# A change to a kernel

A Trainium2 kernel in raw Bass. Each change is traced through the code before it is run; then its result is given, and at the end why.

## The inputs

From the reference program:

~~~python
kernel_name = 'mk_vit_tower_cls_d4_tok_img1024_r4_8cb123'
~~~

The reference program's inputs, by name, type and shape:

~~~text
x: float32 [32, 3, 64, 64]
cls_tok: float32 [1, 1, 256]
L0_tok_W: float32 [256, 768]
L0_tok_b: float32 [256]
L0_tok_pos_emb: float32 [16, 256]
L0_attn_W_q: float32 [256, 256]
L0_attn_W_k: float32 [256, 256]
L0_attn_W_v: float32 [256, 256]
L0_ffn_Wr: float32 [8, 256]
L0_ffn_Wqkv: float32 [8, 256, 384]
L0_ffn_Wo: float32 [8, 128, 256]
L1_attn_W_in: float32 [1024, 256]
L1_attn_conv_w: float32 [512, 1, 4]
L1_attn_conv_b: float32 [512]
L1_attn_A_log: float32 [512, 16]
L1_attn_D: float32 [512]
L1_attn_W_out: float32 [256, 512]
L1_ffn_W1: float32 [8, 256, 1024]
L1_ffn_b1: float32 [8, 1024]
L1_ffn_W2: float32 [8, 1024, 256]
L1_ffn_b2: float32 [8, 256]
L1_ffn_Wr: float32 [256, 8]
L1_ffn_br: float32 [8]
L2_attn_w_down_q: float32 [128, 256]
L2_attn_w_down_kv: float32 [128, 256]
L2_attn_w_up_q: float32 [1024, 128]
L2_attn_w_up_k: float32 [1024, 128]
L2_attn_w_up_v: float32 [1024, 128]
L2_attn_w_out: float32 [256, 1024]
L2_attn_ln_scale: float32 [256]
L2_attn_ln_bias: float32 [256]
L2_ffn_gate_w: float32 [8, 256]
L2_ffn_w1: float32 [8, 256, 1408]
L2_ffn_w2: float32 [8, 1408, 256]
L2_ffn_w3: float32 [8, 256, 1408]
L3_attn_Wq: float32 [256, 256]
L3_attn_Wk: float32 [256, 128]
L3_attn_Wv: float32 [256, 128]
L3_attn_Wo: float32 [256, 256]
L3_attn_lambda_q1: float32 [8]
L3_attn_lambda_k1: float32 [8]
L3_attn_lambda_q2: float32 [8]
L3_attn_lambda_k2: float32 [8]
L3_attn_rms_w: float32 [16]
L3_ffn_W: float32 [32, 256, 256]
L3_ffn_b: float32 [32, 256]
L3_ffn_ids: int32 [8]
L3_ffn_weights: float32 [8]
~~~

## The kernel

This version passes the check below. Parts that the changes do not touch are left out, as marked.

~~~python
from contextlib import ExitStack
import numpy as np
import concourse.bass as bass
from concourse import mybir
F32 = mybir.dt.float32
I32 = mybir.dt.int32
F32R = mybir.dt.float32r
ALU = mybir.AluOpType
ACT = mybir.ActivationFunctionType
AX = mybir.AxisListType
BATCH = 32
SEQ = 17
# ... lines 13 to 51 left out
QUADS = BATCH // 4
SLOT = 32
# ... lines 54 to 57 left out
def constants():
# ... lines 59 to 61 left out
    parts["ident"] = np.eye(128)
# ... lines 63 to 104 left out
def build(nc, dram, out, stop=99):
    CONST, const_np = constants()
    ctx = ExitStack()
    with ctx:
# ... lines 109 to 148 left out
        with nc.sbuf_tensor("ring", [128, 4 * PIECE], F32) as RING:
            with nc.sbuf_tensor("bc", [128, HEAD + TAIL], F32) as BC:
# ... lines 151 to 153 left out
        PS = ctx.enter_context(nc.psum_tensor("PS", [128, 8, 512], F32))
# ... lines 155 to 169 left out
        ident = const("ident")
# ... lines 171 to 177 left out
        (qk0, v0, sm0, p0, pt0, mx0, sum0), _ = carve(
            BC, 0, [(4, TOK), (TILES, D), (TILES, ROWS), (TILES, ROWS), (TILES, ROWS), (TILES,), (2 * TILES,)])
        (sg, sel, t8a, t8b, m8, r8), f0a = carve(
            RING, ADAPT * KD * D, [(TOK,), (2, TOK), (TOK,), (TOK,), (2, BATCH), (BATCH,)])
        assert f0a <= 4 * PIECE
        (G, xg, poh, qkv, prod, GT, avt, av, xp, rt), f0b = carve(
            BC, 0, [(TILES, 2 * E0 * GROUP), (KD, 2 * E0 * BATCH), (2 * E0, BATCH), (4, 450), (512,),
                    (4, TOK), (4, 128), (4, 128), (4, D), (6, 256)])
        assert f0b <= HEAD + TAIL - 14544, f0b
        PAIR = [2 * n * TOK for n in STEPPED]
        (cv, xc, delta, bx, sres, hs_ring, st0, st1), mend = carve(
            BC, 0, [(INNER, TOK), (INNER, TOK), (INNER, TOK), (INNER, TOK), (INNER, TOK), (RINGS, TOK), (PAIR[0],), (PAIR[1],)])
        assert mend <= HEAD + TAIL, mend
        (xpad,), _ = carve(BC, mend - PAIR[1], [(INNER, BATCH * (SEQ + 3))])
        (bx_flat,), _ = carve(BC, 3 * INNER * TOK, [(INNER * TOK,)])
        stepped = [v.rearrange("p (n t) -> p n t", t=TOK) for v in (st0, st1)]
        half_ident = misc[:, 0:128]
        taps = w_tmp[:, :, :].rearrange("p a b -> p (a b)")
        flat_in = w_in[:, :, :].rearrange("p a b -> p (a b)")
        (act_f1,), end = carve(flat_in, 0, [(3, TOK)])
        assert end <= KD * 8 * 128
        (act_f2, sil), end = carve(flat_in, 0, [(3, HALF), (3, HALF)])
        assert end <= KD * 8 * 128
        (hi1, h1), end = carve(BCR, 0, [(RING1, W1C), (SLOTS1 * 2, TOK)])
        assert end <= HEAD
        (rwb1,), end = carve(BC, end, [(E1, TOK)])
        assert end <= HEAD
        (lo1, xs1), end = carve(RINGR, 0, [(RING1, W1C), (2 * KD, TOK)])
        assert end <= 4 * PIECE
        (raw1,), _ = carve(RING, 0, [(RING1, W1C)])
        (hi2, h2, xs2), end = carve(BCR, 0, [(RING2, W2C), (SLOTS2 * 2, TOK), (2 * KD, TOK)])
        assert end <= HEAD + TAIL
        (lo2,), end = carve(RINGR, 0, [(RING2, W2C)])
        (raw2,), _ = carve(RING, 0, [(RING2, W2C)])
        rwT = w_out[:, :, :].rearrange("p a b -> p (a b)")[:, 0:TOK]
        xn_flat = xn[:, :, :].rearrange("p a b -> p (a b)")
        scaled = xn_flat[:, 0:2 * TOK].rearrange("p (s d t) -> p s d t", s=2, d=KD)
        (rwb2,), end = carve(RING, RING2 * W2C, [(E2 - 1, TOK)])
        assert end <= 4 * PIECE
        rwb2 = [rwb2[:, e, :] for e in range(E2 - 1)]
        rwb2.append(xn_flat[:, TOK:2 * TOK])
        (w_dq, w_dkv, w_uq, w_uk, w_uv, w_o2), end = carve(
            BC, HEAD, [(KD, 128), (KD, 128), (8, 128), (8, 128), (1024,), (8, D)])
        assert end == HEAD + TAIL
        (q2, k2, v2, rt2), a2end = carve(BC, 0, [(8, TOK), (8, TOK), (TILES, H2 * DH2), (8, TOK)])
        (cT,), a2b = carve(BC, a2end, [(2, TOK)])
        assert a2b <= HEAD, a2b
        (yn, gT), _ = carve(BC, a2end - 8 * TOK, [(TILES, D), (KD, TOK)])
        (sm2, p2, pt2, oT2), end = carve(
            BC, a2end - 8 * TOK, [(3, 4 * ROWS), (4, 4 * ROWS), (2, 4 * ROWS), (2 * 8, ROWS)])
        assert end <= HEAD, end
        o2b, _ = carve(misc, 0, [(4,)] * 5)
        A3 = 15744
        assert RING2 * W2C + SLOTS2 * 2 * TOK + 2 * KD * TOK <= A3
        (q3, xTp, vz3, pd3, w_q3, w_q3r, w_k3, w_k3r, w_v3), end = carve(
            BC, A3, [(KD, BATCH * SLOT), (KD, BATCH * SLOT), (QUADS, 4 * 48), (2, H3 * SLOT), (KD, D), (KD, D),
                     (KD, D), (KD, D), (KD, 128)])
        assert end <= HEAD + TAIL, end
        zero3, _ = carve(BC, A3, [(2 * KD * BATCH * SLOT + QUADS * 192 + 2 * H3 * SLOT,)])
        ZEROED = (20, 24, 28, 32)
        ZERO = zero3[0].shape[1] // len(ZEROED)
        (kx3, sm3, p3, pt3, ac3, sq3, aT3), end = carve(
            BC, 0, [(KD, 4, TOK), (3, TOK), (3, TOK), (2, H3 * SLOT), (4, HALF), (4, HALF), (KD, TOK)])
        (mx3, rs3, root3, rec3), end = carve(BC, end, [(3, 2 * H3), (3, 2 * H3), (HALF // 2,), (HALF // 2,)])
        assert end <= A3, end
        (rt3, k3), _ = carve(RING, 0, [(4, TOK), (KD, TOK)])
        (rsc, rtmp, rv2, rsel, rw, rt5), _ = carve(
            LATE, 0, [(TILES, 8), (TILES, 8), (TILES, 8), (2 * TILES, 8), (TILES, 8), (TILES, 12)])
        def bc(ap, dims):
            return ap.broadcast_to(dims)
        def four(ap, n):
            return ap.rearrange("p (a b) -> p a b", a=4)[:, :, 0:n]
        def half(a, s):
            return a[:, HALF * s:HALF * (s + 1)]
        def both(bank):
            return PS[:, bank:bank + 2, 0:HALF]
        def across(bank):
            return PS[:, bank:bank + 2, :].rearrange("p b n -> p (b n)")[:, 0:TOK]
        def halves(ap):
            return ap.rearrange("p (s t) -> p s t", s=2)
        def as_f32(ap):
# ... lines 259 to 264 stand in the diff
        def nth_bn(L, i=0):
            return TILES * MEASURED.index(L) + i + 1
        def nth_T(L, i=0):
            return TILES * FED.index(L) + i + 1
        SUMS = ["f0", "m", "f1", "f2", "a3"]
        def nth_sum(L, i=0):
            return TILES * SUMS.index(L) + i + 1
        def down1_over(engine, q):
            if q % F1C == F1C - 1:
                engine.wait_ge(sem("moe_y"), 2 * (q // F1C + 1))
            else:
                engine.wait_ge(sem("moe_dn"), q + 1 - (q + 1) // F1C)
        def down2_over(engine, q):
            if q % F2C == F2C - 1:
                engine.wait_ge(sem("moe_y"), 2 * (E1 + q // F2C + 1))
            else:
                engine.wait_ge(sem("moe_dn"), C1 - E1 + q + 1 - (q + 1) // F2C)
        def sums(dd, s):
            return PS[:, ACC + 2 * s + dd, 0:HALF]
        def row_at(bank, i):
            return PS[0:E1, bank, HALF + ROWS * (i % 2):HALF + ROWS * (i % 2) + N[i]]
        block = ctx.enter_context(nc.Block())
        @block.sync
        def _(sp):
            loads = {}
            def load(dst, name, s, src=None):
                loads[s] = loads.get(s, 0) + 16
                sp.dma_start(dst, dram[name] if src is None else src).then_inc(sem(s), 16)
            def spread_weights(E, stage, rows):
                row = nc.dram_tensor(f"weight_row_{stage}", (E, TOK), F32).ap()
                sp.wait_ge(sem("moe_rwT"), 3 * stage)
                sp.dma_start(row, rwT[0:E, :]).then_inc(sem("st_row"), 16)
                sp.wait_ge(sem("st_row"), 16 * stage)
                for e in range(E):
                    load(rows[e], None, "ld_rw" if e else "ld_rw0", bc(row[e:e + 1, :], [128, TOK]))
            load(cst[:, :], "consts", "ld_const")
            load(pos[0:2 * SEQ, :], "pos", "ld_tok")
            load(patch, "patches", "ld_tok")
            load(w_tok, "w_tok", "ld_tok")
            load(w_qkv0, "w_qkv0", "ld_qkv0")
            load(ids[0:1, :], "ids", "ld_ids")
            load(w_adp[:, :], "w_adp", "ld_adp")
            load(w_acol[0:ADAPT, :], "w_acol", "ld_adp")
            load(w_r0[:, :, :], "w_r0", "ld_f0")
            load(w_cat, "w_cat", "ld_f0")
            load(w_o0, "w_o0", "ld_f0")
            sp.wait_ge(sem("ld_ids"), 16)
            for a in range(ADAPT):
                r = sp.value_load(ids[0:1, a:a + 1], min_val=0, max_val=31)
                sp.dma_start(raw[:, a, :], dram["w_all"][bass.ds(r, 1), :, :].rearrange("a p n -> p (a n)")).then_inc(sem("ld_raw"), 16)
                sp.dma_start(b_adp[a:a + 1, :], dram["b_all"][bass.ds(r, 1), :]).then_inc(sem("ld_badp"), 16)
            load(w_in[:, :, :], "w_in", "ld_m")
            load(w_out[:, :, :], "w_out", "ld_m")
            load(m_small[:, :, :], "m_small", "ld_m")
            load(w_r1[:, :, :], "w_r1", "ld_f1")
            load(w_br[0:1, :], "w_br", "ld_f1")
            load(w_b1[:, :, :], "w_b1", "ld_f1")
            load(w_b2[0:E1, :], "w_b2", "ld_f1")
            load(w_gate[:, :, :], "w_gate", "ld_f1")
            load(w_ln[:, :, :], "w_ln", "ld_f1")
            load(w_o3[:, :, :], "w_o3", "ld_a3")
            load(w_lam[:, :, :], "w_lam", "ld_a3")
            load(w_rms[:, :], "w_rms", "ld_a3")
            if stop >= 4:
                sp.wait_ge(sem("eff"), 1)
                sp.wait_ge(sem("f0_done"), 1)
                for g in range(C1 // LOADED):
                    q = LOADED * g
                    if q >= RING1:
                        down1_over(sp, q - RING1 + LOADED - 1)
                    load(raw1[:, q % RING1:q % RING1 + LOADED, :].rearrange("p a b -> p (a b)"), None,
                         f"ld_g{g % 4}", dram["ws_1"][g])
                    if g == RING1 // LOADED - 1:
                        spread_weights(E1, 1, [rwb1[:, e, :] for e in range(E1)])
                    if g == 7 and stop >= 5:
                        for name, dst in (("w_dq", w_dq), ("w_dkv", w_dkv), ("w_uq", w_uq), ("w_uk", w_uk),
                                          ("w_uv", w_uv), ("w_o2", w_o2)):
                            load(dst, name, "ld_a2")
            if stop >= 6:
                for g in range(C2 // LOADED):
                    q = LOADED * g
                    if g == 0:
                        sp.wait_ge(sem("moe_y"), 2 * E1)
                    if g == RING2 // LOADED and stop >= 7:
                        sp.wait_ge(sem("a2_done"), 1)
                        for name, dst in (("w_q3", w_q3), ("w_q3r", w_q3r), ("w_k3", w_k3), ("w_k3r", w_k3r),
                                          ("w_v3", w_v3)):
                            load(dst, name, "ld_a3")
                    if q >= RING2:
                        down2_over(sp, q - RING2 + LOADED - 1)
                    load(raw2[:, q % RING2:q % RING2 + LOADED, :].rearrange("p a b -> p (a b)"), None,
                         f"ld_g{g % 3}", dram["ws_2"][g])
                    if g == RING2 // LOADED:
                        spread_weights(E2, 2, rwb2)
            if stop < 8:
                for s, n in loads.items():
                    sp.wait_ge(sem(s), n)
                sp.wait_ge(sem("ld_badp"), 128)
                sp.wait_ge(sem("eff"), 2)
                sp.wait_ge(sem("ld_raw"), 128)
            for i in range(TILES):
                sp.wait_ge(sem("done"), i + 1)
                sp.dma_start(out[T0[i]:T0[i] + N[i], :], h[:N[i], i, :]).then_inc(sem("stored"), 16)
            sp.wait_ge(sem("stored"), 16 * TILES)
        @block.tensor
# ... lines 370 to 376 stand in the diff
                        pe.wait_ge(sem("norm_xT"), nth_T(L, i - 2))
                    src = yn if L == "n2b" else xn
                    for c in range(KD):
                        last = nc.tensor.transpose(PS[:, i % 2, 128 * c:128 * c + N[i]],
                                                   src[:N[i], i, 128 * c:128 * (c + 1)], ident[:N[i], :N[i]])
                    last.then_inc(sem("norm_tr"), 1)
                pe.wait_ge(sem("norm_xT"), nth_T(L, TILES - 1))
            pe.wait_ge(sem("ld_tok"), 48)
            pe.wait_ge(sem("ld_const"), 16)
            for i in range(TILES):
                o = PS[:N[i], i, 0:D]
                for c in range(PK):
                    mm(o, patch[:, c, T0[i]:T0[i] + N[i]], w_tok[:, c, :], c == 0, False)
                mm(o, const("spread")[0:2 * SEQ, 0:N[i]], pos[0:2 * SEQ, :], False, True).then_inc(sem("t_ps"), 1)
            if stop >= 1:
                norm_T("n0")
                pe.wait_ge(sem("ld_qkv0"), 16)
                for j in range(4):
                    for s in range(2):
                        for c in range(KD):
                            last = mm(PS[:, 2 * j + s, 0:HALF], w_qkv0[:, j // 2, c, 128 * (j % 2):128 * (j % 2) + 128],
                                      half(xT[:, c, :], s), c == 0, c == KD - 1)
                    last.then_inc(sem("a0_qk"), 1)
                for i in range(TILES):
                    if i == 0:
                        pe.wait_ge(sem("a0_q_sb"), 1)
                    if i == 2:
                        pe.wait_ge(sem("a0_k_sb"), 1)
                    if i == 4:
                        pe.wait_ge(sem("a0_q_sb"), 2)
                    for c in range(KD):
                        last = mm(PS[:N[i], i, 0:D], xT[:, c, T0[i]:T0[i] + N[i]], w_qkv0[:, 2, c, :],
                                  c == 0, c == KD - 1)
                    last.then_inc(sem("a0_v"), 1)
                pe.wait_ge(sem("a0_k_sb"), 2)
                for i in range(TILES):
                    pe.wait_ge(sem("a0_v_sb"), i + 1)
                    r = slice(T0[i], T0[i] + N[i])
                    for c in range(KD):
                        last = mm(PS[:N[i], i, 0:N[i]], qk0[:, c, r], qk0[:, 2 + c, r], c == 0, c == KD - 1)
                    last.then_inc(sem("a0_s"), 1)
                def probs_T(i):
                    pe.wait_ge(sem("a0_p"), i + 1)
                    nc.tensor.transpose(PS[:N[i], i, 128:128 + N[i]], p0[:N[i], i, 0:N[i]],
                                        ident[:N[i], :N[i]]).then_inc(sem("a0_t"), 1)
                def mix(i):
                    pe.wait_ge(sem("a0_pt"), i + 1)
                    mm(PS[:N[i], i, 256:512], pt0[:N[i], i, 0:N[i]], v0[:N[i], i, :]).then_inc(sem("a0_o"), 1)
                probs_T(0)
                for i in range(1, TILES):
                    probs_T(i)
                    mix(i - 1)
                mix(TILES - 1)
            if stop >= 2:
                norm_T("n0f")
                pe.wait_ge(sem("ld_f0"), 48)
                for s in range(2):
# ... lines 434 to 439 stand in the diff
                        last = nc.tensor.transpose(PS[:N[i], 4, (2 * i + k) * E0:(2 * i + k + 1) * E0],
                                                   sel[0:E0, k, T0[i]:T0[i] + N[i]], ident[0:E0, 0:E0])
                last.then_inc(sem("f0_selT"), 1)
                for i in range(TILES):
                    pe.wait_ge(sem("f0_G"), i + 1)
                    if i >= 2:
                        pe.wait_ge(sem("f0_xg"), i - 1)
                    w = 2 * E0 * WIDTH[i]
                    b = 5 + i % 2
                    for c in range(KD):
                        mm(PS[:, b, 112 * c:112 * c + w], xn[:N[i], i, 128 * c:128 * c + 128], G[:N[i], i, 0:w])
                    mm(PS[0:SEQ, b, 224:224 + w], const("place")[:N[i], :], G[:N[i], i, 0:w]).then_inc(sem("f0_g"), 1)
                pe.wait_ge(sem("f0_xg"), TILES)
                for gk in range(4):
                    g, k = gk // 2, gk % 2
                    rows = lambda e4: slice(32 * e4, 32 * e4 + 32)
                    slots = lambda e: slice((k * E0 + e) * BATCH, (k * E0 + e + 1) * BATCH)
                    for c in range(KD):
                        for e4 in range(4):
                            e = 4 * g + e4
                            mm(PS[rows(e4), gk, 0:QKVW], xg[:, c, slots(e)], w_cat[:, c, e, :], c == 0, c == KD - 1)
                    for e4 in range(4):
# ... lines 462 to 467 stand in the diff
                last.then_inc(sem("f0_avt"), 1)
                pe.wait_ge(sem("f0_avt_sb"), 1)
                for gk in range(4):
                    for e4 in range(4):
                        last = mm(PS[32 * e4:32 * e4 + 32, gk, 0:D], avt[:, gk, 32 * e4:32 * e4 + 32],
                                  w_o0[:, 4 * (gk // 2) + e4, :])
                    last.then_inc(sem("f0_x"), 1)
                pe.wait_ge(sem("f0_xp"), 4)
                pe.wait_ge(sem("f0_GT"), 4)
                for i in range(TILES):
                    b = 5 + i % 3
                    if i >= 3:
                        pe.wait_ge(sem("sum_h"), nth_sum("f0", i - 3))
                    for gk in range(4):
                        last = mm(PS[:N[i], b, 0:D], GT[:, gk, T0[i]:T0[i] + N[i]], xp[:, gk, :], gk == 0, gk == 3)
                    last.then_inc(sem("sum_ps"), 1)
            if stop >= 3:
                norm_T("n1")
                pe.wait_ge(sem("ld_m"), 48)
                def project_in(m, b):
                    for s in range(2):
                        for c in range(KD):
                            last = mm(PS[:, b + s, 0:HALF], w_in[:, c, 128 * m:128 * m + 128], half(xT[:, c, :], s),
                                      c == 0, c == KD - 1)
                    last.then_inc(sem("m_x"), 1)
                for m in range(INNER):
                    project_in(m, 2 * m)
                pe.wait_ge(sem("m_in"), 4)
                pe.wait_ge(sem("m_taps"), 1)
                for s in range(2):
                    rows = xpad[:, INNER - 1, :].rearrange("p (b t) -> p b t", b=BATCH)[:, 16 * s:16 * s + 16, :]
                    for k in range(4):
                        last = mm(PS[:, 2 + s, 0:HALF].rearrange("p (b t) -> p b t", t=SEQ),
                                  taps[:, 128 * k:128 * k + 128], rows[:, :, k:k + SEQ], k == 0, k == 3)
                last.then_inc(sem("m_conv3"), 1)
                project_in(4, 4)
                project_in(5, 6)
                for m in (6, 7):
                    pe.wait_ge(sem("m_res"), m - 5)
                    project_in(m, 4 + 2 * (m % 2))
                def plane_sum(c, plane, n):
                    for s in range(2):
                        last = mm(PS[:, 4 + 2 * (c % 2) + s, 0:HALF], half_ident, half(plane, s), n == 0, n == STATE - 1)
                    return last
                def scanned_sums(c, planes, shift=0):
                    for n in planes:
                        k = SCAN0[c] + n
                        if n == 0 and c < 2:
                            pe.wait_ge(sem("m_res"), 3 + c)
                        if n == 0 and c >= 2:
                            pe.wait_ge(sem("m_t1"), c - 1)
                        pe.wait_ge(sem("m_hs"), k + 1)
                        plane_sum(c, hs_ring[:, k % RINGS, :], n + shift).then_inc(sem("m_sum"), 1)
                def stepped_sums(c, first):
                    g = c // 2
                    pe.wait_ge(sem("m_hp"), g + 1)
                    for n in range(STEPPED[g]):
                        last = plane_sum(c, stepped[g][:, 2 * n + c % 2, :], first + n)
                    if c < INNER - 1:
                        last.then_inc(sem("m_y_ps"), 1)
                def project_out(c, tiles):
                    for i in tiles:
                        o = PS[:N[i], 4 + i // 2, D * (i % 2):D * (i % 2) + D] if i < 4 else PS[:N[i], 0, 0:D]
                        last = nc.tensor.matmul(o, cv[:, c, T0[i]:T0[i] + N[i]], w_out[:, c, :], start=c == 0 and i % 2 == 0,
                                                stop=c == INNER - 1, skip_group_check=True)
                        if c == INNER - 1:
                            last.then_inc(sem("sum_ps"), 1)
                scanned_sums(0, range(SCANNED[0]))
                scanned_sums(1, range(SCANNED[1]))
                stepped_sums(0, SCANNED[0])
                stepped_sums(1, SCANNED[1])
                scanned_sums(2, range(SCANNED[2]))
                scanned_sums(3, range(6))
                stepped_sums(2, SCANNED[2])
                stepped_sums(3, 6)
                scanned_sums(3, range(6, 9), STEPPED[1])
                pe.wait_ge(sem("m_t1"), 3)
                pe.wait_ge(sem("m_y"), 2)
                project_out(0, range(4))
                project_out(1, range(4))
# ... lines 548 to 554 left out
            def weight_row(E, tiles, banks):
                for i, b in zip(tiles, banks):
                    last = nc.tensor.transpose(row_at(b, i)[0:E], rw[:N[i], i, 0:E], ident[:N[i], :N[i]])
                return last
            def back(stage):
                for i in range(TILES):
                    if i == 4:
                        pe.wait_ge(sem("moe_ev"), 2 * stage - 1)
                    if stage == 1:
                        mm(PS[:N[i], i, 0:D], rwT[0:E1, T0[i]:T0[i] + N[i]], w_b2[0:E1, :])
                for i in range(TILES):
                    pe.wait_ge(sem("moe_ev"), 2 * stage - (1 if T0[i] + N[i] <= HALF else 0))
                    for dd in range(KD):
                        last = nc.tensor.matmul(PS[:N[i], i, 128 * dd:128 * dd + 128], xT[:, dd, T0[i]:T0[i] + N[i]], ident,
                                                start=stage == 2 and dd == 0, stop=True, skip_group_check=True)
                    last.then_inc(sem("sum_ps"), 1)
            def down(C, chunks, offset, w, hidden):
                for s in range(2):
                    if C % chunks == 0 and offset + C // chunks >= 1:
                        pe.wait_ge(sem("moe_acc"), 2 * (offset + C // chunks - 1) + s + 1)
                    for dd in range(KD):
                        for a, b in PARTS:
                            last = mm(sums(dd, s), w[b][:, 128 * dd:128 * dd + 128], half(hidden[a], s),
# ... lines 578 to 582 left out
            if stop >= 4:
                norm_T("n1f")
                pe.wait_ge(sem("ld_f1"), 96)
                for i in range(TILES):
                    for c in range(KD):
                        mm(PS[:N[i], 7, 8 * i:8 * i + 8], xT[:, c, T0[i]:T0[i] + N[i]], w_r1[:, c, :], c == 0, False)
                    last = mm(PS[:N[i], 7, 8 * i:8 * i + 8], const("one")[0:1, :N[i]], w_br[0:1, :], False, True)
                last.then_inc(sem("moe_sc"), 1)
                def up1(C):
# ... lines 592 to 595 left out
                    for s in range(2):
                        for k in range(KD):
                            for a, b in PARTS:
                                last = mm(PS[:, 2 * (C % 2) + s, 0:HALF], w[a][:, k, :], half(xs1[:, KD * b + k, :], s),
# ... lines 600 to 618 left out
            if stop >= 5:
                norm_T("n2b")
                pe.wait_ge(sem("ld_a2"), 96)
                for j, w in enumerate((w_dq, w_dkv)):
                    for s in range(2):
                        for c in range(KD):
                            last = mm(PS[:, 2 + 2 * j + s, 0:HALF], w[:, c, :], half(gT[:, c, :], s), c == 0, c == KD - 1)
                    last.then_inc(sem("a2_c"), 1)
                pe.wait_ge(sem("a2_c_sb"), 2)
                def values2(n):
# ... lines 629 to 631 left out
                    mm(PS[:N[i], 6 + g, :], cT[:, 1, T0[i]:T0[i] + N[i]], w_uv[:, 512 * g:512 * g + 512])\
                        .then_inc(sem("a2_v"), 1)
                for n in range(16):
# ... lines 635 to 638 left out
                    for eo in range(2):
                        last = mm(PS[:, 2 * (n % 3) + eo, 0:HALF], (w_uq, w_uk)[j][:, 2 * pp + eo, :], half(cT[:, j, :], s))
# ... lines 641 to 647 left out
                def scores2(u):
# ... lines 649 to 652 left out
                    for eo in range(2):
                        for b in range(4):
                            w = slice(32 * b, 32 * b + 32)
                            last = mm(PS[:N[i], b, 0:N[i]], q2[w, 2 * g + eo, r], k2[w, 2 * g + eo, r], eo == 0, eo == 1)
                    last.then_inc(sem("u_s"), 1)
                def probs2(u):
# ... lines 659 to 662 left out
                    for hh in range(4):
                        last = nc.tensor.transpose(PS[:N[i], 4 + u % 2, 128 * hh:128 * hh + N[i]],
                                                   p2[:N[i], u % 4, ROWS * hh:ROWS * hh + N[i]], ident[:N[i], :N[i]])
                    last.then_inc(sem("u_t"), 1)
                def mix2(u):
# ... lines 668 to 671 left out
                    for hh in range(4):
                        q = DH2 * (hh % 2)
                        last = mm(PS[q:q + DH2, 6, 128 * (hh // 2):128 * (hh // 2) + N[i]],
# ... lines 675 to 677 left out
                def project2(i):
# ... lines 679 to 681 left out
                    for c in range(8):
                        last = mm(PS[:N[i], 7, 0:D], oT2[:, 8 * (i % 2) + c, 0:N[i]], w_o2[:, c, :], c == 0, c == 7)
# ... lines 684 to 693 left out
            if stop >= 6:
                norm_T("n2f")
                pe.wait_ge(sem("ld_f1"), 96)
                for i in range(TILES):
                    for c in range(KD):
                        last = mm(PS[:N[i], 7, 8 * i:8 * i + E2], xT[:, c, T0[i]:T0[i] + N[i]], w_gate[:, c, :],
                                  c == 0, c == KD - 1)
                last.then_inc(sem("moe_sc"), 1)
                def up2(C, s):
# ... lines 703 to 707 left out
                    for j in range(2):
                        w = [v[:, C % RING2, KD * 128 * j:KD * 128 * (j + 1)].rearrange("p (k m) -> p k m", k=KD)
                             for v in (hi2, lo2)]
                        for k in range(KD):
                            for a, b in PARTS:
                                last = mm(PS[:, 2 * (u % 2) + j, 0:HALF], w[a][:, k, :], half(xs2[:, KD * b + k, :], s),
                                          k == 0 and a == b, k == KD - 1 and a == LO)
                    if u == 8:
                        pe.wait_ge(sem("moe_rw"), 2)
                    if 8 <= u <= 10:
                        tiles = range(2 * (u - 8), min(2 * (u - 7), TILES))
                        last = weight_row(E2, tiles, [2 * (u % 2)] * 2)
                    last.then_inc(sem("f2_z"), 1)
                def down2(C):
                    pe.wait_ge(sem("f2_h"), 2 * (C + 1))
                    down(C, F2C, E1, [v[:, C % RING2, 2 * KD * 128:W2C] for v in (hi2, lo2)],
                         [h2[:, 2 * (C % SLOTS2) + a, :] for a in (HI, LO)])
                pe.wait_ge(sem("moe_x"), 2)
                pe.wait_ge(sem("moe_rs"), 2)
                for C in range(C2 + LAG2):
                    if C < C2:
                        up2(C, 0)
                        up2(C, 1)
                    if C >= LAG2:
                        down2(C - LAG2)
                back(2)
            if stop >= 7:
                norm_T("n3")
                pe.wait_ge(sem("ld_a3"), 128)
                pe.wait_ge(sem("a3_zero"), len(ZEROED))
                for i in range(QUADS):
                    for c in range(KD):
                        last = mm(PS[:, 6 + i // 4, 128 * (i % 4):128 * (i % 4) + 128],
                                  xTp[:, c, 128 * i:128 * i + 128], w_v3[:, c, :], c == 0, c == KD - 1)
                    if i % 4 == 3:
                        last.then_inc(sem("a3_v"), 1)
                for n in range(8):
                    w = ((w_k3, w_k3r), (w_q3, w_q3r))[n // 4][n % 2][:, :, 128 * (n // 2 % 2):128 * (n // 2 % 2) + 128]
                    if n >= 3:
                        pe.wait_ge(sem("a3_rope"), n - 2)
                    for s in range(2):
                        for c in range(KD):
                            last = mm(PS[:, 2 * (n % 3) + s, 0:HALF].rearrange("p (b t) -> p b t", t=SEQ), w[:, c, :],
                                      xTp[:, c, 512 * s:512 * s + 512].rearrange("p (b t) -> p b t", t=SLOT)[:, :, 0:SEQ],
                                      c == 0, c == KD - 1)
                    last.then_inc(sem("a3_pj"), 1)
                pe.wait_ge(sem("a3_rope"), 8)
                pe.wait_ge(sem("a3_kx"), 8)
                pe.wait_ge(sem("a3_q"), 2)
                pe.wait_ge(sem("a3_vz"), QUADS)
                def scores3(u):
                    if u >= 1:
                        pe.wait_ge(sem("u_sm"), UNITS2 + u)
                    for c in range(KD):
                        for z in range(4):
                            for j in range(4):
                                a = (z + j) % 4
                                r = slice(32 * a, 32 * a + 32)
                                b = 4 * u + j
                                last = mm(PS[32 * j:32 * j + 32, a, 68 * c:68 * c + 68].rearrange("p (m k) -> p m k", m=4),
                                          q3[r, c, SLOT * b:SLOT * b + SLOT], kx3[r, c, :, SEQ * b:SEQ * b + SEQ])
                    last.then_inc(sem("u_s"), 1)
                def mix3(u):
                    pe.wait_ge(sem("u_pt"), UNITS2 + u + 1)
                    for c in range(KD):
                        for z in range(4):
                            for j in range(4):
                                a = (z + j) % 4
                                r = slice(32 * j, 32 * j + SEQ)
                                w = 48 * a + 16 * c
                                last = mm(PS[32 * a:32 * a + 32, 4 + j, 34 * u:34 * u + 34].rearrange("p (h q) -> p h q", h=2),
                                          vz3[r, u, w:w + 32],
                                          pt3[r, u % 2, :].rearrange("p (h q) -> p h q", q=SLOT)[:, 4 * a + 2 * c:4 * a + 2 * c + 2, 0:SEQ],
                                          c == 0, c == 1)
                    last.then_inc(sem("a3_o"), 1)
                for u in range(QUADS + 3):
                    if u < QUADS:
                        scores3(u)
                    if u >= 3:
                        mix3(u - 3)
                for j in range(4):
                    if j % 2 == 0:
                        pe.wait_ge(sem("a3_sq"), j // 2 + 1)
                    for hh in range(2):
                        last = mm(PS[32 * j:32 * j + 32, 0, 0:HALF // 2].rearrange("p (i q) -> p i q", q=SEQ),
# ... lines 793 to 798 stand in the diff
                        r = slice(32 * j, 32 * j + 32)
                        last = mm(PS[:, 4 - 4 * hh + j, 0:136], const("sel")[r, 128 * hh:128 * hh + 128], rec3[r, :])
                    last.then_inc(sem("a3_bc"), 1)
                for i in range(TILES):
                    if i == 0:
                        pe.wait_ge(sem("a3_at"), 2)
                        pe.wait_ge(sem("a3_wo"), 1)
                    if i >= 4:
                        pe.wait_ge(sem("sum_h"), nth_sum("a3", i - 4))
                    for hh in range(2):
                        last = mm(PS[:N[i], i % 4, 0:D], aT3[:, hh, T0[i]:T0[i] + N[i]], w_o3[:, hh, :],
                                  hh == 0, hh == 1)
                    last.then_inc(sem("sum_ps"), 1)
            if stop >= 8:
                pe.wait_ge(sem("ld_badp"), 16 * ADAPT)
                pe.wait_ge(sem("eff"), 2)
                mm(PS[:ROWS, 7, 0:D], w_arep[0:ADAPT, 0:ROWS], b_adp[0:ADAPT, :]).then_inc(sem("f3_b"), 1)
                norm_T("n3f")
                for i in range(TILES):
                    o = PS[:N[i], 2 + i, 0:D]
                    for c in range(KD):
                        last = mm(o, xT[:, c, T0[i]:T0[i] + N[i]], w_eff[:, c, :], c == 0, c == KD - 1)
                    last.then_inc(sem("f3_y"), 1)
        @block.gpsimd
        def _(pool):
            done = [0]
            def link(ins):
                done[0] += 1
                ins.then_inc(sem("pool_chain"), 1)
                pool.wait_ge(sem("pool_chain"), done[0])
            def rstd_of(L):
                for z, (a, b) in enumerate(((0, EARLY), (EARLY, TILES))):
                    pool.wait_ge(sem("norm_var"), 2 * MEASURED.index(L) + z + 1)
                    w = 2 if L == "n2" else 1
                    nc.gpsimd.tensor_tensor(rstd[:ROWS, 0:w, a:b], var[:ROWS, 0:w, a:b],
                                            bc(const("mhalf")[:ROWS, :].unsqueeze(1), [ROWS, w, b - a]),
                                            ALU.pow).then_inc(sem("norm_rstd"), 1)
            pool.wait_ge(sem("ld_const"), 16)
            rstd_of("n0")
            pool.wait_ge(sem("ld_adp"), 32)
            link(nc.gpsimd.tensor_scalar(w_arep[0:ADAPT, :], const("one")[0:ADAPT, 0:ROWS], w_acol[0:ADAPT, 0:1], 1.0,
                                    ALU.mult, ALU.mult))
            pool.wait_ge(sem("ld_raw"), 16 * ADAPT)
            eff = w_eff[:, :, :].rearrange("p a b -> p (a b)")
            tmp = w_tmp[:, :, :].rearrange("p a b -> p (a b)")
            link(nc.gpsimd.tensor_scalar(eff, raw[:, 0, :], w_adp[:, 0:1], 1.0, ALU.mult, ALU.mult))
            for a in range(1, ADAPT):
                link(nc.gpsimd.tensor_scalar(tmp, raw[:, a, :], w_adp[:, a:a + 1], 1.0, ALU.mult, ALU.mult))
                ins = nc.gpsimd.tensor_tensor(eff, eff, tmp, ALU.add)
                if a < ADAPT - 1:
                    link(ins)
            ins.then_inc(sem("eff"), 1)
            pool.wait_ge(sem("eff"), 1)
            nc.gpsimd.memset(w_tmp[:, 0, 0:1], 0.0).then_inc(sem("eff"), 1)
            for L in ("n0f", "n1"):
                rstd_of(L)
            if stop >= 3:
                pool.wait_ge(sem("f0_done"), 1)
                for c in range(INNER):
                    last = nc.gpsimd.memset(xpad[:, c, :].rearrange("p (b t) -> p b t", b=BATCH)[:, :, 0:3], 0.0)
                last.then_inc(sem("m_pad"), 1)
                pool.wait_ge(sem("ld_m"), 48)
                nc.gpsimd.tensor_scalar(half_ident, ident, 0.5, 1.0, ALU.mult, ALU.mult)
                for k in range(4):
                    last = nc.gpsimd.tensor_scalar(taps[:, 128 * k:128 * k + 128], ident, m_small[:, INNER - 1, k:k + 1], 1.0,
                                                   ALU.mult, ALU.mult)
                last.then_inc(sem("m_taps"), 1)
                for g in range(2):
                    now = lambda t: (st0, st1)[g].rearrange("p (n q t) -> p n q t", n=STEPPED[g], t=SEQ)[:, :, :, t]
                    b_t = lambda t: bc(bx_flat.rearrange("p (g q t) -> p g q t", g=2, t=SEQ)[:, g, :, t].unsqueeze(1),
                                       [128, STEPPED[g], 2 * BATCH])
                    pool.wait_ge(sem("m_bx"), 2 * g + 2)
                    pool.wait_ge(sem("m_ap"), 2 * (g + 1) * STEPPED[0] + 2 * g * (STEPPED[1] - STEPPED[0]))
                    link(nc.gpsimd.tensor_copy(now(0), b_t(0)))
                    for t in range(1, SEQ):
                        link(nc.gpsimd.tensor_tensor(now(t), now(t), now(t - 1), ALU.mult))
                        ins = nc.gpsimd.tensor_tensor(now(t), now(t), b_t(t), ALU.add)
                        if t < SEQ - 1:
                            link(ins)
                    ins.then_inc(sem("m_hp"), 1)
                    pool.wait_ge(sem("m_hp"), g + 1)
            if stop >= 4:
                rstd_of("n1f")
                pool.wait_ge(sem("norm_xn"), nth("n1f", TILES - 1))
# ... lines 883 to 911 left out
            if stop >= 6:
                rstd_of("n2f")
                pool.wait_ge(sem("norm_xn"), nth("n2f", TILES - 1))
# ... lines 915 to 921 left out
                rstd_of("n3")
            if stop >= 7:
# ... lines 924 to 940 left out
                rstd_of("n3f")
        @block.scalar
        def _(act):
# ... lines 944 to 949 left out
            def norm_T(L):
                for i in range(TILES):
                    act.wait_ge(sem("norm_tr"), nth_T(L, i))
                    src = PS[:, i % 2, 0:256].rearrange("p (c n) -> p c n", c=KD)[:, :, 0:N[i]]
                    if L == "n2b":
# ... lines 955 to 957 left out
                    elif L == "n3":
# ... lines 959 to 967 left out
            if stop >= 1:
                norm_T("n0")
# ... lines 970 to 984 left out
            if stop >= 2:
                norm_T("n0f")
# ... lines 987 to 1067 left out
            if stop >= 4:
# ... lines 1069 to 1076 left out
                norm_T("n1f")
# ... lines 1078 to 1100 left out
            if stop >= 5:
                act.wait_ge(sem("ld_f1"), 96)
                norm_T("n2b")
# ... lines 1104 to 1141 left out
            if stop >= 6:
# ... lines 1143 to 1156 left out
                norm_T("n2f")
# ... lines 1158 to 1173 left out
            if stop >= 7:
                norm_T("n3")
# ... lines 1176 to 1198 left out
            if stop >= 8:
                norm_T("n3f")
        @block.vector
        def _(dve):
# ... lines 1203 to 1208 left out
            def norm_stats(L, i, src, ready=None):
# ... lines 1210 to 1213 left out
                if i >= 2:
                    dve.wait_ge(sem("norm_bn"), nth_bn(L, i - 2))
                    ins = V.bn_aggr(mv[:N[i - 2], i - 2, :], st[:N[i - 2], i - 2, :])
                    if i - 1 in (EARLY, TILES):
# ... lines 1218 to 1220 left out
                        if L == "n2":
# ... lines 1222 to 1224 left out
            def norm(L, src, dst, ready=None):
                norm_stats(L, TILES, src, ready)
                norm_stats(L, TILES + 1, src)
                for w, to in ((1, yn), (0, dst)) if L == "n2" else ((0, dst),):
                    for i in range(TILES):
                        if i in (0, EARLY):
                            dve.wait_ge(sem("norm_rstd"), 2 * MEASURED.index(L) + (1 if i == 0 else 2))
# ... lines 1232 to 1275 left out
            def split_x(L, parts, ready):
                dve.wait_ge(sem("norm_xT"), nth_T(L, TILES - 1))
# ... lines 1278 to 1280 left out
            def add_out(stage, banks, L, share=1):
                for i in range(TILES):
# ... lines 1283 to 1286 left out
                    norm_stats(L, i, h, ("sum_h", nth_sum(stage, i - 1)))
                norm(L, h, xn, ("sum_h", nth_sum(stage, TILES - 1)))
            V.memset(mv[:, :, :], 1.0)
            link(V.memset(misc[:, D:900], 0.0))
            for i in range(TILES):
                dve.wait_ge(sem("t_ps"), i + 1)
                V.tensor_copy(h[:N[i], i, :], PS[:N[i], i, 0:D]).then_inc(sem("h_new"), 1)
                norm_stats("n0", i, h, ("h_new", i))
            norm("n0", h, xn, ("h_new", TILES))
            if stop >= 1:
# ... lines 1297 to 1308 left out
                for i in range(TILES):
# ... lines 1310 to 1314 left out
                    norm_stats("n0f", i, h, ("h_new", TILES + i))
                norm("n0f", h, xn, ("h_new", 2 * TILES))
# ... lines 1317 to 1383 left out
            if stop >= 3:
# ... lines 1385 to 1454 left out
                add_out("m", [4, 4, 5, 5, 0], "n1f", 2)
            if stop >= 4:
                R = slice(0, ROWS)
                split_x("n1f", xs1, "moe_x")
# ... lines 1459 to 1491 left out
            if stop >= 5:
# ... lines 1493 to 1531 left out
                def out2(i):
                    dve.wait_ge(sem("a2_out"), i + 1)
                    V.tensor_tensor(h[:N[i], i, :], PS[:N[i], 7, 0:D], h[:N[i], i, :], ALU.add).then_inc(sem("a2_h"), 1)
                    norm_stats("n2f", i, h, ("a2_h", i))
# ... lines 1536 to 1544 left out
                norm("n2f", h, xn)
            if stop >= 6:
                R = slice(0, ROWS)
                split_x("n2f", xs2, "moe_x")
# ... lines 1549 to 1601 left out
                add_out("f2", list(range(TILES)), "n3")
            if stop >= 7:
# ... lines 1604 to 1677 left out
                add_out("a3", [i % 4 for i in range(TILES)], "n3f")
            if stop >= 8:
                dve.wait_ge(sem("f3_b"), 1)
# ... lines 1681 to 1767 left out
~~~

## The check

Each version is built for the chip and then run in the instruction-level simulator with its race detector on. The run must end, and the outputs must be finite and agree with the reference within bounds. A version can fail by a data race, a semaphore race, a deadlock, NaN or inf, wrong values, a read of memory that it has not written, or a refusal by the build. The simulator fills memory that was never written with NaN and refuses most reads of bytes that still belong to an earlier tile.

## Change 1, to the kernel above

~~~diff
--- before.py
+++ after.py
@@ -259,6 +259,7 @@
             return ap.bitcast(F32)
         NORMS = ["n0", "n0f", "n1", "n1f", "n2b", "n2", "n2f", "n3", "n3f"]
         FED = [x for x in NORMS if x != "n2"]
+        SPARE = {"n0": (7, 8), "n0f": (7, 14), "n1f": (7, 14), "n2b": (7, 14), "n2f": (5, 14), "n3": (7, 14), "n3f": (6, 12)}
         MEASURED = [x for x in NORMS if x != "n2b"]
         def nth(L, i=0):
             return TILES * NORMS.index(L) + i + 1
@@ -370,7 +371,12 @@
         def _(pe):
             def mm(dst, lhsT, rhs, start=True, stop=True):
                 return nc.tensor.matmul(dst, lhsT, rhs, start=start, stop=stop)
+            def keep_busy(bank, n):
+                for _ in range(n):
+                    mm(PS[:, bank, 0:128], ident, ident)
             def norm_T(L):
+                if L in SPARE:
+                    keep_busy(*SPARE[L])
                 for i in range(TILES):
                     pe.wait_ge(sem("norm_xn"), nth(L, i))
                     if i >= 2:
@@ -434,6 +440,7 @@
                     for c in range(KD):
                         last = mm(PS[0:E0, 2 + s, 0:HALF], w_r0[:, c, :], half(xT[:, c, :], s), c == 0, c == KD - 1)
                 last.then_inc(sem("f0_lg"), 1)
+                keep_busy(7, 40)
                 pe.wait_ge(sem("f0_sel"), 1)
                 for i in range(TILES):
                     for k in range(2):
@@ -462,6 +469,7 @@
                         last = mm(PS[rows(e4), gk, QKVW:QKVW + 65], poh[0:SEQ, k * E0 + 4 * g + e4, :],
                                   const("rope0")[0:SEQ, :])
                     last.then_inc(sem("f0_qkv"), 1)
+                keep_busy(7, 38)
                 pe.wait_ge(sem("f0_av"), 1)
                 for gk in range(4):
                     last = nc.tensor.transpose(PS[:, 4, 128 * gk:128 * gk + 128], av[:, gk, :], ident)
@@ -793,6 +801,7 @@
                                   const("blk")[:, SLOT * hh:SLOT * hh + SLOT],
                                   sq3[:, j, :].rearrange("p (i h q) -> p i h q", h=2, q=SEQ)[:, :, hh, :], hh == 0, hh == 1)
                 last.then_inc(sem("a3_ss"), 1)
+                keep_busy(3, 10)
                 pe.wait_ge(sem("a3_r"), 1)
                 for hh in range(2):
                     for j in range(4):
~~~

### Trace

1. The hunks, in order.
   - `SPARE` maps a norm name to (bank, count). It covers n0, n0f, n1f, n2b and n3 on bank 7, n2f on bank 5, and n3f on bank 6. `n1` is absent.
   - `keep_busy(bank, n)` issues n matmuls `mm(PS[:, bank, 0:128], ident, ident)`. `norm_T` calls it before its first wait.
   - After `f0_lg`: bank 7, 40 times. After `f0_qkv`: bank 7, 38 times. After `a3_ss`: bank 3, 10 times.
   - No semaphore is incremented or waited on.

2. Operands. `ident` is 128x128, already used as a matmul operand in `back` and in every transpose. It comes with `load(cst[:, :], "consts", "ld_const")`, and the PE passes `wait_ge(sem("ld_const"), 16)` before the first `norm_T`. The output is 128 fp32 columns, 512 bytes, inside one bank. Each matmul has start and stop true, so nothing accumulates on old bits. The writes go to PSUM from TensorE, which is legal.

3. n0, bank 7. Token matmuls use banks 0 to 4, read by the DVE. Bank 7 has had no user. The next writer is the j=3, s=1 projection at `2 * j + s` = 7, on the PE with start at c=0. PE matmuls complete in order, so it follows cleanly.

4. n0f, bank 7. Is the j=3 projection still being read? The value tiles guard bank 0 by `a0_q_sb` 1, bank 2 by `a0_k_sb` 1 and bank 4 by `a0_q_sb` 2. That leaves `pe.wait_ge(sem("a0_k_sb"), 2)` for banks 6 and 7, and it precedes the scores. Scores, transposes and mixes use banks 0 to 4 only. The fillers come after that wait.

5. The f0 fillers. Logits sit in banks 2 and 3, selT in bank 4, G products in `5 + i % 2`, i.e. 5, 6, 5, 6, 5. qkv goes to banks 0 to 3 and avt to bank 4. Bank 7 is first needed at `b = 5 + i % 3` for i=2, after both fillers. The producer of `GT` is left out, but no PE write feeds bank 7 for it. After those sums bank 7 holds tile 2 for the DVE; the next `norm_T("n1")` has no entry in `SPARE`, so no filler overwrites it.

6. n1f, bank 7. Plane sums for c=3 use `4 + 2 * (c % 2) + s` = 6 and 7. `project_out(3)` needs `cv[:, 3]`, made from both halves of that sum, before it can run. Its wait lies in lines 548 to 554, left out, but the matmul's own operand needs it. Outputs go to banks 4, 5 and 0, as `[4, 4, 5, 5, 0]` confirms. Bank 7 is therefore drained when the fillers issue, and the router scores written there come later on the PE.

7. n2b and n3, bank 7. Up projections use banks 0 to 3, so the accumulators `ACC + 2 * s + dd` fill 4 to 7; bank 7 is dd=1, s=1. `back` waits `moe_ev` at `2 * stage` for any tile past HALF, which includes the last tile: 2 for stage 1 and 4 for stage 2. It then reads `xT` for both dd, so the second half's evacuation covers both banks. The outputs of `back` are in banks 0 to 4, so the DVE reading them during the fillers touches other banks.

8. n2f, bank 5. Is bank 7 or bank 5 the live one? `out2` reads `PS[:N[i], 7, 0:D]`, perhaps still during the fillers, and bank 5 differs. Bank 5 holds the odd units' `4 + u % 2` transposes. Their copies feed `mix2`, whose output feeds `project2`, all before `norm_T("n2f")`. The exact waits at 668 to 671 are left out, yet the mix operand is that copy. Later accumulators restart in bank 5 after the fillers.

9. The a3 filler, bank 3. `scores3` writes banks 0 to 3, with u=7 the last. `mix3(7)` waits `u_pt` at `UNITS2 + 8`, which follows the softmax read of those scores. Mix outputs are in banks 4 to 7, and `a3_ss` data is in bank 0. The DVE or ACT reading bank 0 does not meet bank 3. The broadcast with hh=1, j=3 writes 4-4+3 = 3 after the fillers, by the same PE.

10. n3f, bank 6. Bank 7 holds the bias from `f3_b`, so a filler there would destroy it; the filler uses 6. Bank 6 last held the broadcast hh=0, j=2, read before `a3_at` 2, which the PE waits on at i=0. Output tiles use `i % 4`, banks 0 to 3. `2 + i` reaches bank 6 at i=4, after the fillers, with a fresh start at c=0.

11. Order and liveness. The fillers wait on nothing and signal nothing, so no count shifts and no cycle appears. Later increments remain attached to the same real matmuls. The Trainium skill's PSUM page makes a shared bank between two engines the hazard; each filler bank has no outstanding reader on the printed lines.

12. Weighing. No fault is found. The riskiest access is the bank 7 filler at n2b and n3, closed by `pe.wait_ge(sem("moe_ev"), 2 * stage - ...)` on the last tile. The left-out waits around n1f and n2f leave a small doubt. The forecast is a pass.

Verdict before the run: it passes the check (chance of passing: 90 in 100).

### Result

The version passed the check. It also gave the right result on a Trainium2 chip.

## Why change 1 passed

A near version failed with a data race:

~~~text
PsumBankConflict: PSUM bank conflict (core 0): DVE READ(PS) and the earlier PE WRITE(PS) both use PSUM bank 7, partitions 0-31, and nothing orders them: the earlier instruction is PE instruction #4811 and engine DVE is only synchronized with PE instructions through #4799.
Prior Instruction I-5871 :  PE Matmult out=[dt.float32@PS_set+3584:[[4096, 128], [1, 128]]] in=[dt.float32@cst_set:[[1683, 128], [1, 128]], dt.float32@cst_set:[[1683, 128], [1, 128]]] start_tensor_calc=True stop_tensor_calc=True tile_size=(128, 128) tile_position=(0, 0) 
[cut]
~~~

From that version to this one:

~~~diff
--- before.py
+++ after.py
@@ -260,5 +260,5 @@
         NORMS = ["n0", "n0f", "n1", "n1f", "n2b", "n2", "n2f", "n3", "n3f"]
         FED = [x for x in NORMS if x != "n2"]
-        SPARE = {"n0": (7, 8), "n0f": (7, 14), "n1f": (7, 14), "n2b": (7, 14), "n2f": (5, 14), "n3": (7, 14), "n3f": (7, 12)}
+        SPARE = {"n0": (7, 8), "n0f": (7, 14), "n1f": (7, 14), "n2b": (7, 14), "n2f": (5, 14), "n3": (7, 14), "n3f": (6, 12)}
         MEASURED = [x for x in NORMS if x != "n2b"]
         def nth(L, i=0):
~~~

The easiest place to break is `"n3f": (6, 12)`. Just before `norm_T("n3f")` the PE writes the bias with `mm(PS[:ROWS, 7, 0:D], ...)` and increments `f3_b`. The DVE passes `dve.wait_ge(sem("f3_b"), 1)` and may then use bank 7 while the PE runs on.

The near version had `(7, 12)`. Its message shows a PE write of `ident` by `ident` at `PS_set+3584`, which is 7 × 512, so bank 7. The DVE is synchronized through #4799 and the conflicting write is #4811, exactly 12 instructions later. The likely reading is that #4799 is the `f3_b` matmul and #4811 the last filler. The fillers also write over columns 0 to 127 of the bias.

Bank 6 has no such reader. It last held the broadcast with hh=0, j=2 (4 - 0 + 2), and the PE waits `a3_at` for 2 before the a3 outputs; the reads behind that semaphore are left out. Those outputs use banks 0 to 3, and bank 6 is next written by the PE itself at `2 + i` for i=4.

The deciding rule is in the message and in the Trainium skill's PSUM page: two engines must be ordered per bank and quadrant, whatever bytes they touch.

The trace in hindsight. Step 10 decided it: it names the bias in bank 7 and the move to bank 6, which the near version's message confirms. Step 12 ranked the bank 7 filler at n2b and n3 as riskiest, while the fault actually seen was at n3f. Steps 6 and 8 rested on left-out waits, and steps 4, 7, 9 and 10 inferred from semaphore names which reads came before an increment. The clean race check settles those orders for the checker, and the chip run gave the right result.

To carry over. When filler matmuls with no semaphore are added, list for each call the reads and writes by other engines in that bank and its quadrants that may not be over, and require a PE wait that covers them, or a barrier, before the filler; a result just signalled, such as the bias under `f3_b`, makes its bank unavailable to these 128-partition fillers, whatever columns they write, until its reader is done.
